# A change to a kernel

A Trainium2 kernel in raw Bass. Each change is traced through the code before it is run; then its result is given, and at the end why.

## The inputs

From the reference program:

~~~python
kernel_name = 'mk_vit_tower_d1_tok_img2048_r4_2ebb69'
~~~

The reference program's inputs, by name, type and shape:

~~~text
x: float32 [4, 1, 128, 128]
L0_tok_blocks: float32 [512, 64]
L0_attn_w_qkv: float32 [1536, 512]
L0_attn_w_proj: float32 [512, 512]
L0_attn_b_proj: float32 [512]
L0_ffn_up_weight: float32 [2048, 512]
L0_ffn_down_weight: float32 [512, 2048]
L0_ffn_up_scale: float32 [2048]
L0_ffn_down_scale: float32 [512]
L0_ffn_output_scale: float32 [1]
~~~

## The kernel

This version passes the check below. Parts that the changes do not touch are left out, as marked.

~~~python
import concourse.bass as bass
from concourse import mybir
from contextlib import ExitStack
P = 128
B, HW, K8 = 4, 128, 8
L = (HW // K8) ** 2
TOK = B * L
PIX = K8 * K8
C = 512
HD = 32
HID = 2048
CT = C // P
TT = TOK // P
TPB = L // P
ST = HID // P
CH = 4 * P
TPC = CH // P
NH = P // HD
G1 = P + NH
BIAS, ONE = 64, 96
XW = ONE + 2
HALF = 0.5
WARM = 5
LN_EPS = 1e-5
ATT_EPS = 1e-15
def vit_tower(nc, uf_t, uf_tok, blocks, blocks_t, w_qkv, w_proj, b_proj, w_up, w_down, up_scale, down_scale,
              out_scale, out):
    f32, f32r = mybir.dt.float32, mybir.dt.float32r
    ALU = mybir.AluOpType
    ACT = mybir.ActivationFunctionType
    with ExitStack() as ctx:
        def sb(name, shape, dt=f32):
            return ctx.enter_context(nc.sbuf_tensor(name, shape, dt))
        def early(*specs):
            with ExitStack() as short:
                return [short.enter_context(nc.sbuf_tensor(n, s, d)) for n, s, d in specs]
        def sem(name):
            return ctx.enter_context(nc.semaphore(name))
# ... lines 39 to 42 left out
        k_again, g_hi, g_lo, blk, uft, sq_junk = early(
            ("k_again", [P, 2, 4, C], f32), ("g_hi", [P, 2, C], f32r), ("g_lo", [P, 2, C], f32r),
            ("blk", [P, CT, PIX], f32), ("uft", [P, TT, PIX], f32), ("sq_junk", [P, TT, PIX], f32))
        _, _, kq_full = early(("k_too", [P, 2, 4, C], f32), ("g_too", [P, 4, C], f32), ("kq_full", [P, 2, C], f32))
        dn_raw = sb("dn_raw", [P, ST, C])
        q0_hi, q0_lo = early(("q0_hi", [P, CT, CH], f32r), ("q0_lo", [P, CT, CH], f32r))
        x2t1_hi, x2t1_lo = sb("x2t1_hi", [P, CT, CH], f32r), sb("x2t1_lo", [P, CT, CH], f32r)
# ... lines 50 to 52 left out
        u1, u2, ma, mb, xa, xa_hi, xa_lo = early(
            ("u1", [P, TOK], f32r), ("u2", [P, TOK], f32r), ("ma", [P, 2 * C], f32r), ("mb", [P, 2 * C], f32r),
            ("xa", [P, TT, XW], f32), ("xa_hi", [P, TT, XW], f32r), ("xa_lo", [P, TT, XW], f32r))
        x2 = sb("x2", [P, 2, C])
        up_sgn, dn_sgn = sb("up_sgn", [P, 2, CT, P], f32r), sb("dn_sgn", [P, 2, C], f32r)
# ... lines 58 to 62 left out
        at_lo = sb("at_lo", [P, 2, CT, P], f32r)
        h_sb = sb("h_sb", [P, TT, C])
        v_hi, v_lo = sb("v_hi", [P, CT, G1], f32r), sb("v_lo", [P, CT, G1], f32r)
        vk = sb("vk", [P, CT, G1])
        vk_hi, vk_lo = sb("vk_hi", [P, 2, CT, G1], f32r), sb("vk_lo", [P, 2, CT, G1], f32r)
        (bp_b,) = early(("bp_b", [P, C], f32))
        ds_b = sb("ds_b", [P, C])
        os_b = sb("os_b", [P, 1])
        us = sb("us", [P, ST])
        ident = sb("ident", [P, P])
        mean_w = sb("mean_w", [P, P])
        pick = sb("pick", [P, P])
        mask = sb("mask", [P, G1])
        sqb, sqa = sb("sqb", [P, CT]), sb("sqa", [P, TT])
        shift, sd0 = sb("shift", [P, 2]), sb("sd0", [P, 1])
        st1, mv1 = sb("st1", [P, TT, 6]), sb("mv1", [P, TT, 2])
        ve1, sd1, y1, t1, rs1, rr1, es1 = (sb(n, [P, TT]) for n in ("ve1", "sd1", "y1", "t1", "rs1", "rr1", "es1"))
        st2, mv2 = sb("st2", [P, TT, 6]), sb("mv2", [P, TT, 2])
        ve2, sd2, y2, t2, rs2 = (sb(n, [P, TT]) for n in ("ve2", "sd2", "y2", "t2", "rs2"))
        den, rden = sb("den", [P, 2, CT, NH]), sb("rden", [P, 2, CT, NH])
        ps = ctx.enter_context(nc.psum_tensor("ps", [P, 8, C], f32))
# ... lines 84 to 104 left out
            sem("m_done"), sem("m_hi"), sem("m_lo"), sem("m_dup"), sem("vh_done"), sem("vl_done"))
        kq_done, kq_hi, kq_lo = sem("kq_done"), sem("kq_hi"), sem("kq_lo")
        kq_copy, kq_plo = sem("kq_copy"), sem("kq_plo")
        g_done, gh_done, gl_done = sem("g_done"), sem("gh_done"), sem("gl_done")
        vk_done, vk_full, vkh_done, vkl_done = sem("vk_done"), sem("vk_full"), sem("vkh_done"), sem("vkl_done")
        out_done, att_done = sem("out_done"), sem("att_done")
        t_done, th_done, tl_done = sem("t_done"), sem("th_done"), sem("tl_done")
        wph_done, wpl_done = sem("wph_done"), sem("wpl_done")
        proj_done, h2_done, ve2_done, sd2_done, rs2_done, x2_done = (
            sem("proj_done"), sem("h2_done"), sem("ve2_done"), sem("sd2_done"), sem("rs2_done"), sem("x2_done"))
        upsgn_done, dnsgn_done, up_done, dn_done = sem("upsgn_done"), sem("dnsgn_done"), sem("up_done"), sem("dn_done")
        relu_done, hidh_done, hidl_done, acc_done, mul_done, fin_done = (
            sem("relu_done"), sem("hidh_done"), sem("hidl_done"), sem("acc_done"), sem("mul_done"), sem("fin_done"))
        fin_v = sem("fin_v")
        v_step = sem("v_step")
        order = [("kq", u) for u in range(4)] + [("M", 1), ("M", 2), ("kq", 4), ("kq", 5), ("G", 0), ("kq", 6), ("kq", 7),
                                                 ("G", 1), ("kq", 8), ("kq", 9), ("VK", 0), ("kq", 10), ("VK", 1)]
        order += [("kq", 11), ("kq", 12), ("out", 0), ("kq", 13), ("G", 2), ("out", 1), ("aT", 0), ("kq", 14),
                  ("kq", 15), ("G", 3), ("out", 2), ("VK", 2), ("aT", 1), ("out", 3), ("VK", 3), ("aT", 2),
                  ("proj", 0), ("aT", 3), ("proj", 1), ("ln", 0), ("proj", 2), ("xT", 0), ("ln", 1), ("proj", 3),
                  ("out", 4), ("xT", 1), ("ln", 2), ("out", 5), ("xT", 2), ("ln", 3), ("aT", 4), ("proj", 4),
                  ("xT", 3)]
        shared = [key for key in order if key[0] in ("G", "aT", "xT")]
        side = [[("ln", 4), ("aT", 5)], [("xT", 4)], []]
        for i in range(TPC + 1, TT):
            side += [[("proj", i), ("ln", i)], [("out", i + 1)] if i + 1 < TT else [], [("xT", i)]]
            side += [[("aT", i + 1)]] if i + 1 < TT else []
        ffn = [("up", 0), ("up", 1)] + [(kind, s + (kind == "up") * 2) for s in range(6) for kind in ("down", "up")]
        for step, more in zip(ffn, side):
            order += [step] + more
        turns = {key: n for n, key in enumerate([key for key in order if key[0] in ("aT", "xT")])}
        kq_bank = 3 * [0, 1, 2, 3] + [2, 3, 0, 1]
        def bank_of(kind, i):
            if (kind, i) in shared:
                return 4 + shared.index((kind, i)) % 2
            return 6 if kind == "aT" else 7
        def low_half_of(key):
            return (gl_done, key[1] + 1) if key[0] == "G" else (tl_done, turns[key] + 1)
        acc_bank = [[2, 3, 4, 5], [6, 7, 2, 3]]
        g_cols = [slice(g * P, (g + 1) * P) for g in range(CT)]
        x2t = [(x2t0_hi, x2t0_lo), (x2t1_hi, x2t1_lo)]
        three = [(0, 0), (0, 1), (1, 0)]
        qs, vs, gs, vks, wps, ats, xas, ks = (((q0_hi, q0_lo), (q1_hi, q1_lo)), (v_hi, v_lo), (g_hi, g_lo),
                                              (vk_hi, vk_lo), (wp_hi, wp_lo), (at_hi, at_lo), (xa_hi, xa_lo),
                                              (k_hi, k_lo))
        def is_k(u):
            return u < 4 or 8 <= u < 12
        def k_tile(u):
            return u if u < 4 else u - 4
        def out_banks(i):
            return 2 * (i % 2) if i < TPC + 2 else 6
        def proj_bank(i):
            return 6 + i % 2 if i <= TPC else 7
        def two_banks(first):
            return ps[:, first:first + 2, 0:2 * G1].rearrange("p a (g c) -> p a g c", g=2)
        block = ctx.enter_context(nc.Block())
        @block.sync
        def _(sp):
            w_v = w_qkv.rearrange("(t p) c -> p t c", p=P)
            sp.dma_start(blk[:], blocks.rearrange("(t p) j -> p t j", p=P)).then_inc(ld_blk, 16)
            sp.dma_start(bt[PIX:P, :], blocks_t).then_inc(ld_sq, 16)
            sp.dma_start(bt[0:PIX, :], blocks_t).then_inc(ld_bt, 16)
            for i, col in enumerate((C, 0, 2 * C)):
                for half in range(2):
                    rows = slice(2 * half, 2 * half + 2)
                    sp.dma_start(w_sb[:, rows, col:col + C], w_v[:, rows, col:col + C]).then_inc(ld_w[2 * i + half], 16)
                    if i == 0 and half == 0:
                        sp.dma_start(uf_raw[0:PIX, :], uf_t).then_inc(ld_uf, 16)
                        sp.dma_start(uf_raw[PIX:P, :], uf_t).then_inc(ld_uf, 16)
                if i == 0:
                    sp.dma_start(uft[:], uf_tok).then_inc(ld_uft, 16)
# ... lines 176 to 183 left out
            for i in range(4):
                cols = slice(i * HID // 4, (i + 1) * HID // 4)
                sp.dma_start(up_raw[:, :, cols], up_v[:, :, cols]).then_inc(ld_up[i], 16)
            sp.wait_ge(h_bias, TT)
            sp.dma_start(ds_b[:], down_scale.to_broadcast([P, C])).then_inc(ld_ds, 16)
            sp.wait_ge(vk_done, B)
# ... lines 190 to 193 left out
            out_v = out.rearrange("(t p) c -> p t c", p=P)
            for t in range(TPC):
                sp.wait_ge(fin_done, t + 1)
                sp.dma_start(out_v[:, t, :], h_sb[:, t, :]).then_inc(st_out, 16)
            for t, finished, count in ((4, fin_done, 5), (5, fin_done, 6), (6, fin_v, 1), (7, fin_v, 2)):
                sp.wait_ge(finished, count)
                sp.dma_start(out_v[:, t, :], h_sb[:, t, :]).then_inc(st_out, 16)
            sp.wait_ge(st_out, 16 * TT)
        @block.gpsimd
        def _(pool):
# ... lines 204 to 248 left out
            pool.wait_ge(ld_wp, 16)
            nc.gpsimd.tensor_scalar(wp_hi[:], wp_raw[:], 1.0, 0.0, ALU.mult, ALU.add).then_inc(wph_done, 1)
            pool.wait_ge(wph_done, 1)
            nc.gpsimd.tensor_tensor(wp_lo[:], wp_raw[:], wp_hi[:].bitcast(f32), ALU.subtract).then_inc(wpl_done, 1)
            pool.wait_ge(ld_bp, 16)
            def add_bias(tiles):
                for t in tiles:
                    pool.wait_ge(h_stat, t + 1)
                    nc.gpsimd.tensor_tensor(h_sb[:, t, :], h_sb[:, t, :], bp_b[:], ALU.add).then_inc(h_bias, 1)
# ... lines 258 to 274 left out
            pool.wait_ge(ld_os, 32)
            nc.gpsimd.tensor_scalar(ds_b[:], ds_b[:], os_b[:, 0:1], 0.0, ALU.mult, ALU.add).then_inc(ds_done, 1)
            for t in range(TPC + 2):
                pool.wait_ge(mul_done, t + 1)
                nc.gpsimd.tensor_tensor(h_sb[:, t, :], scaled[:, t % 2, :], h_sb[:, t, :], ALU.add).then_inc(fin_done, 1)
        @block.scalar
        def _(act):
# ... lines 282 to 294 left out
            def high_halves(a, b, cols, bank, done, count, hi, lo, dup):
                high_half(a, cols, bank, done, count, hi)
                duplicates(a, b, cols, bank, count, lo, dup)
            def high_half(a, cols, bank, done, count, hi):
                act.wait_ge(done, count)
                nc.scalar.activation(a[0:ONE + 1, cols], ps[0:ONE + 1, bank, :], ACT.Copy).then_inc(hi, 1)
            def duplicates(a, b, cols, bank, count, lo, dup):
                act.wait_ge(lo, count)
                nc.scalar.activation(b[BIAS:BIAS + 1, cols], ps[BIAS:BIAS + 1, bank, :], ACT.Copy).then_inc(dup, 1)
                nc.scalar.activation(a[PIX:P, cols], ps[0:PIX, bank, :], ACT.Copy).then_inc(dup, 1)
# ... lines 305 to 307 left out
            act.wait_ge(sqa_done, 1)
            for t in range(TT):
                act.wait_ge(h_done, t + 1)
                nc.scalar.activation(h_sb[:, t, :], ps[:, t % 3, :], ACT.Identity,
# ... lines 312 to 316 left out
            def sign_up(step, c):
                nc.scalar.activation(up_sgn[:, step % 2], up_raw[:, :, bass.ds(c * P, P)], ACT.Sign).then_inc(upsgn_done, 1)
            def sign_down(step, c):
                nc.scalar.activation(dn_sgn[:, step % 2], dn_raw[:, c, :], ACT.Sign).then_inc(dnsgn_done, 1)
            def relu(step, c, wait):
                act.wait_ge(up_done, wait)
                nc.scalar.activation(hid[:, step % 2, :], ps[:, step % 2, :], ACT.Relu,
                                     scale=us[:, bass.ds(c, 1)]).then_inc(relu_done, 1)
            for kind, i in order:
                if kind == "M" and i == 1:
                    duplicates(ma, mb, slice(C, 2 * C), 5, 2, m_lo, m_dup)
                elif kind == "M":
                    act.wait_ge(m_done, 3)
                    act.wait_ge(v_zero, 2)
                    nc.scalar.activation(v_hi[0:BIAS + 1, :, 0:P],
                                         ps[0:BIAS + 1, 6, :].rearrange("p (g c) -> p g c", g=CT),
                                         ACT.Copy).then_inc(vh_done, 1)
                elif kind == "kq":
                    act.wait_ge(kq_done, i + 1)
                    if is_k(i):
# ... lines 337 to 339 left out
                        dst = k_hi[:, t % 4, :]
                    else:
                        dst = qs[i // 8][0][:, i % 4, :]
                    nc.scalar.activation(dst, ps[:, kq_bank[i], :], ACT.Relu).then_inc(kq_hi, 1)
# ... lines 344 to 349 left out
                elif kind == "G":
# ... lines 351 to 353 left out
                    nc.scalar.activation(g_hi[0:XW, i % 2, :], ps[0:XW, bank_of("G", i), :],
                                         ACT.Copy).then_inc(gh_done, 1)
                elif kind == "VK":
                    act.wait_ge(vk_full, i + 1)
                    if i >= 2:
                        act.wait_ge(out_done, TPB * (i - 1))
                    nc.scalar.activation(vk_hi[:, i % 2], vk[:], ACT.Copy).then_inc(vkh_done, 1)
                elif kind in ("aT", "xT"):
                    n = turns[(kind, i)]
                    act.wait_ge(t_done, n + 1)
                    src = ps[:, bank_of(kind, i), :].rearrange("p (g c) -> p g c", g=CT)
                    if kind == "aT":
                        if i >= 2:
                            act.wait_ge(proj_done, i - 1)
                        dst = at_hi[:, i % 2]
                    else:
                        dst = x2t[i // TPC][0][:, :, (i % TPC) * P:(i % TPC + 1) * P]
                    nc.scalar.activation(dst, src, ACT.Copy).then_inc(th_done, 1)
                elif kind == "proj":
                    act.wait_ge(ve2_done, i + 1)
                    nc.scalar.activation(sd2[:, i:i + 1], ve2[:, i:i + 1], ACT.Sqrt).then_inc(sd2_done, 1)
                    if i == 3:
# ... lines 376 to 378 left out
                        sign_up(1, 1)
                        act.wait_ge(ld_os, 32)
                elif kind == "up":
                    relu(i, i, i + 1)
                    if i == 1:
                        act.wait_ge(ld_dn[0], 16)
                        sign_down(0, 0)
                        act.wait_ge(ld_up[1], 16)
                    if i == 6:
                        act.wait_ge(ld_up[2], 16)
                    sign_up(i + 2, i + 2)
                elif kind == "down":
                    if i >= 1:
                        act.wait_ge(dn_done, i)
                        act.wait_ge(ld_dn[1 if i < 5 else 2], 16)
                    sign_down(i + 1, i + 1)
            act.wait_ge(ld_up[3], 16)
            act.wait_ge(ld_dn[3], 16)
            for first, downs, pairs in ((0, 0, 3), (ST, ST - 1, 1)):
                with act.Fori(pairs, ST // 2 - 2) as pair:
                    for d in range(2):
                        s = 2 * pair + d
                        act.wait_ge(dn_done, s + downs)
                        sign_down(d + 1, s + 1)
                        relu(d, s + 2, s + (first + 3))
                        sign_up(d, s + 4)
                for d in range(2):
                    s = ST - 4 + d
                    act.wait_ge(dn_done, downs + s)
                    sign_down(d + 1, s + 1)
                    relu(d, s + 2, first + s + 3)
                    if first == 0:
                        sign_up(d, d)
                if first == 0:
                    for s in range(4):
                        down = ST - 2 + s
                        if s == 2:
                            act.wait_ge(acc_done, TPC)
                        else:
                            act.wait_ge(dn_done, down - (s == 3))
                        sign_down(down + 1, (down + 1) % ST)
                        relu(s, s, ST + s + 1)
                        sign_up(s, s + 2)
                else:
                    act.wait_ge(dn_done, 2 * ST - 3)
                    sign_down(1, ST - 1)
        @block.vector
        def _(dve):
            steps = [0]
            def chain(ins):
                steps[0] += 1
                ins.then_inc(v_step, 1)
                dve.wait_ge(v_step, steps[0])
            def rsqrt(y, t, ve, sd, rs):
                chain(nc.vector.reciprocal(y, sd))
                chain(nc.vector.tensor_tensor(t, y, y, ALU.mult))
                chain(nc.vector.tensor_tensor(t, t, ve, ALU.mult))
                chain(nc.vector.tensor_scalar(t, t, -0.5, 1.5, ALU.mult, ALU.add))
                return nc.vector.tensor_tensor(rs, y, t, ALU.mult)
            nc.vector.memset(u2[PIX:P, :].bitcast(f32), 0.0).then_inc(u2_zero, 1)
            dve.wait_ge(u2_zero, 1)
            nc.vector.memset(u2[BIAS:BIAS + 1, :].bitcast(f32), 1.0).then_inc(u2_set, 1)
            nc.vector.memset(u2[ONE:ONE + 1, :].bitcast(f32), 1.0).then_inc(u2_set, 1)
            dve.wait_ge(sqb_done, CT)
            dve.wait_ge(ba_zero, 1)
            for col in (BIAS, ONE):
                nc.vector.tensor_copy(ba[:, :, col], sqb[:]).then_inc(ba_sq, 1)
            dve.wait_ge(ld_bt, 16)
            nc.vector.tensor_scalar(bt[0:PIX, :], bt[0:PIX, :], -HALF, None, ALU.add).then_inc(bt_mid, 1)
            mean = [ps[:, 7, n * P:(n + 1) * P].unsqueeze(1).to_broadcast([P, CT, P]) for n in range(2)]
            dve.wait_ge(mean_done, 1)
            nc.vector.tensor_tensor(bc0[:], ba[:], mean[0], ALU.subtract).then_inc(bc0_done, 1)
            dve.wait_ge(ld_uf, 32)
            nc.vector.tensor_scalar(u1[:], uf_raw[:], -HALF, None, ALU.add).then_inc(u1_hi, 1)
            dve.wait_ge(mean_done, 2)
# ... lines 454 to 461 left out
            dve.wait_ge(uft_mid, 1)
            chain(nc.vector.scalar_tensor_tensor(sq_junk[:], uft[:], 1.0 / PIX, uft[:], op0=ALU.mult, op1=ALU.mult))
            nc.vector.reduce_sum(sqa[:], sq_junk[:], mybir.AxisListType.X).then_inc(sqa_done, 1)
            def m_low(i):
                dve.wait_ge(m_hi, i + 1)
                dve.wait_ge(mb_zero, 1)
                cols = slice(i * C, (i + 1) * C)
                nc.vector.tensor_tensor(mb[0:ONE + 1, cols], ps[0:ONE + 1, 4 + i, :], ma[0:ONE + 1, cols].bitcast(f32),
                                        ALU.subtract).then_inc(m_lo, 1)
            for t in range(TT):
                dve.wait_ge(h_out, t + 1)
                nc.vector.bn_stats(st1[:, t, :], h_sb[:, t, :]).then_inc(h_stat, 1)
            m_low(0)
            dve.wait_ge(h_stat, TT)
            for t in range(TT):
                last = nc.vector.bn_aggr(mv1[:, t, :], st1[:, t, :])
            chain(last)
            nc.vector.tensor_scalar(ve1[:], mv1[:, :, 1], LN_EPS, None, ALU.add).then_inc(ve1_done, 1)
            def features():
                dve.wait_ge(sd1_done, 1)
                dve.wait_ge(ve1_done, 1)
                chain(rsqrt(y1[:], t1[:], ve1[:], sd1[:], rs1[:]))
                chain(nc.vector.tensor_tensor(rr1[:], rs1[:], rs1[:], ALU.mult))
                dve.wait_ge(xa_zero, 1)
                nc.vector.tensor_tensor(xa[:, :, 0:PIX], uft[:], rr1[:].unsqueeze(2).to_broadcast([P, TT, PIX]),
                                        ALU.mult)
                nc.vector.tensor_copy(xa[:, :, BIAS], rr1[:])
                chain(nc.vector.tensor_copy(xa[:, :, ONE], rs1[:]))
                nc.vector.scalar_tensor_tensor(es1[:], ve1[:], ATT_EPS, rs1[:], op0=ALU.mult, op1=ALU.mult)
                chain(nc.vector.tensor_copy(xa_hi[:], xa[:]))
                nc.vector.tensor_tensor(xa_lo[:], xa[:], xa_hi[:].bitcast(f32), ALU.subtract).then_inc(xa_done, 1)
            def hidden(slot, relu_wait, hi_wait):
                dve.wait_ge(relu_done, relu_wait)
                nc.vector.tensor_copy(hid_hi[:, slot, :], hid[:, slot, :]).then_inc(hidh_done, 1)
                dve.wait_ge(hidh_done, hi_wait)
                nc.vector.tensor_tensor(hid_lo[:, slot, :], hid[:, slot, :], hid_hi[:, slot, :].bitcast(f32),
                                        ALU.subtract).then_inc(hidl_done, 1)
            def scale_sums(chunk, i):
                t = chunk * TPC + i
                dve.wait_ge(acc_done, t + 1)
                if t == 0:
                    dve.wait_ge(ds_done, 1)
                if t >= 2:
                    dve.wait_ge(fin_done, t - 1)
                nc.vector.tensor_tensor(scaled[:, i % 2, :], ps[:, acc_bank[chunk][i], :], ds_b[:],
                                        ALU.mult).then_inc(mul_done, 1)
            features()
            m_low(1)
            for kind, i in order:
                if kind == "M" and i == 2:
                    dve.wait_ge(vh_done, 1)
                    nc.vector.tensor_tensor(v_lo[0:BIAS + 1, :, 0:P],
                                            ps[0:BIAS + 1, 6, :].rearrange("p (g c) -> p g c", g=CT),
                                            v_hi[0:BIAS + 1, :, 0:P].bitcast(f32), ALU.subtract).then_inc(vl_done, 1)
                elif kind == "kq" and i < 8:
                    dve.wait_ge(kq_hi, i + 1)
                    if is_k(i):
                        t = k_tile(i)
                        dst, hi = k_lo[:, t % 4, :], k_hi[:, t % 4, :]
                    else:
                        hi, dst = (half[:, i % 4, :] for half in qs[i // 8])
                    nc.vector.scalar_tensor_tensor(dst, ps[:, i % 4, :], 0.0, hi.bitcast(f32), op0=ALU.max,
                                                   op1=ALU.subtract).then_inc(kq_lo, 1)
                elif kind == "G":
                    dve.wait_ge(gh_done, i + 1)
                    nc.vector.tensor_tensor(g_lo[0:XW, i % 2, :], ps[0:XW, bank_of("G", i), :],
                                            g_hi[0:XW, i % 2, :].bitcast(f32), ALU.subtract).then_inc(gl_done, 1)
                elif kind == "VK":
                    dve.wait_ge(vk_done, i + 1)
                    if i == 0:
                        dve.wait_ge(mask_set, 2 * NH)
                    else:
                        dve.wait_ge(vkl_done, i)
                    nc.vector.tensor_tensor(vk[:].rearrange("p (a g) c -> p a g c", a=2), two_banks(6),
                                            mask[:].unsqueeze(1).unsqueeze(1).to_broadcast([P, 2, 2, G1]),
                                            ALU.mult).then_inc(vk_full, 1)
                    if i < 2:
                        dve.wait_ge(vkh_done, i + 1)
                        nc.vector.tensor_tensor(vk_lo[:, i % 2], vk[:], vk_hi[:, i % 2].bitcast(f32),
                                                ALU.subtract).then_inc(vkl_done, 1)
                elif kind == "out":
                    dve.wait_ge(out_done, i + 1)
                    if i == 0:
                        dve.wait_ge(wpl_done, 1)
                    else:
                        dve.wait_ge(att_done, 2 * i)
                    o = two_banks(out_banks(i))
                    chain(nc.vector.tensor_scalar(den[:, i % 2].rearrange("p (a g) h -> p a g h", a=2), o[:, :, :, P:G1],
                                                  es1[:, i:i + 1], None, ALU.add))
                    chain(nc.vector.reciprocal(rden[:, i % 2], den[:, i % 2]))
                    if i >= 2:
                        dve.wait_ge(t_done, turns[("aT", i - 2)] + 1)
                    for a in range(2):
                        nc.vector.tensor_tensor(
                            att[:, i % 2, a * 2 * P:(a + 1) * 2 * P].rearrange("p (g h d) -> p g h d", g=2, h=NH),
                            o[:, a, :, 0:P].rearrange("p g (h d) -> p g h d", h=NH),
                            rden[:, i % 2, 2 * a:2 * a + 2, :].unsqueeze(3).to_broadcast([P, 2, NH, HD]),
                            ALU.mult).then_inc(att_done, 1)
                elif kind in ("aT", "xT"):
                    n = turns[(kind, i)]
                    dve.wait_ge(th_done, n + 1)
                    src = ps[:, bank_of(kind, i), :].rearrange("p (g c) -> p g c", g=CT)
                    if kind == "aT":
                        dst, hi = at_lo[:, i % 2], at_hi[:, i % 2]
                    else:
                        cols = slice((i % TPC) * P, (i % TPC + 1) * P)
                        dst, hi = x2t[i // TPC][1][:, :, cols], x2t[i // TPC][0][:, :, cols]
                    nc.vector.tensor_tensor(dst, src, hi.bitcast(f32), ALU.subtract).then_inc(tl_done, 1)
                elif kind == "proj":
                    dve.wait_ge(proj_done, i + 1)
                    dve.wait_ge(h_bias, i + 1)
                    nc.vector.tensor_tensor(h_sb[:, i, :], ps[:, proj_bank(i), :], h_sb[:, i, :],
                                            ALU.add).then_inc(h2_done, 1)
                    dve.wait_ge(h2_done, i + 1)
                    chain(nc.vector.bn_stats(st2[:, i, :], h_sb[:, i, :]))
                    chain(nc.vector.bn_aggr(mv2[:, i, :], st2[:, i, :]))
                    nc.vector.tensor_scalar(ve2[:, i:i + 1], mv2[:, i, 1:2], LN_EPS, None,
                                            ALU.add).then_inc(ve2_done, 1)
                elif kind == "ln":
                    dve.wait_ge(sd2_done, i + 1)
                    one = slice(i, i + 1)
                    rsqrt(y2[:, one], t2[:, one], ve2[:, one], sd2[:, one], rs2[:, one]).then_inc(rs2_done, 1)
                    dve.wait_ge(rs2_done, i + 1)
                    if i == 0:
                        dve.wait_ge(kq_done, 16)
                    if i >= 2:
                        dve.wait_ge(t_done, turns[("xT", i - 2)] + 1)
                    nc.vector.tensor_scalar(x2[:, i % 2, :], h_sb[:, i, :], mv2[:, i, 0:1], rs2[:, i:i + 1],
                                            ALU.subtract, ALU.mult).then_inc(x2_done, 1)
                elif kind == "up":
                    if i >= 2:
                        dve.wait_ge(dn_done, i - 1)
                    hidden(i % 2, i + 1, i + 1)
            for chunk, downs, pairs in ((0, 0, 3), (1, ST - 1, 1)):
                first = chunk * ST
                with dve.Fori(pairs, ST // 2 - 1) as pair:
                    for d in range(2):
                        s = 2 * pair + d
                        dve.wait_ge(dn_done, s + (downs + 1))
                        hidden(d, s + (first + 3), s + (first + 3))
                if chunk == 0:
                    for s in range(4):
                        if s == 1:
                            dve.wait_ge(acc_done, TPC)
                        else:
                            dve.wait_ge(dn_done, ST - 1 if s == 0 else ST + s - 2)
                        hidden(s % 2, ST + s + 1, ST + s + 1)
                        if s < 2:
                            scale_sums(0, 2 * s)
                            scale_sums(0, 2 * s + 1)
                else:
                    for i in range(TPC):
                        scale_sums(1, i)
                    for i in (2, 3):
                        t = TPC + i
                        dve.wait_ge(mul_done, t + 1)
                        nc.vector.tensor_tensor(h_sb[:, t, :], scaled[:, i % 2, :], h_sb[:, t, :],
                                                ALU.add).then_inc(fin_v, 1)
        @block.tensor
        def _(pe):
# ... lines 622 to 638 left out
            def centred(i):
                col = (C, 0, 2 * C)[i]
                for t in range(CT):
                    if t % 2 == 0:
                        pe.wait_ge(ld_w[2 * i + t // 2], 16)
                    last = mm(ps[:, 4 + i, :], bc[:, t, :], w_sb[:, t, col:col + C], start=(t == 0), stop=(t == CT - 1))
                last.then_inc(m_done, 1)
# ... lines 646 to 650 left out
            pe.wait_ge(u2_set, 2)
            for t in range(TT):
                if t >= 3:
                    pe.wait_ge(h_out, t - 2)
# ... lines 655 to 657 left out
            centred(1)
            def up(step, chunk, wait):
                pe.wait_ge(upsgn_done, wait)
                for t in range(CT):
                    for part in range(2):
                        last = mm(ps[:, step % 2, :], up_sgn[:, step % 2, t, :], x2t[chunk][part][:, t, :],
                                  start=(part == 0 and t == 0), stop=(part == 1 and t == CT - 1))
                last.then_inc(up_done, 1)
            def down(step, chunk, wait, begin=False, end=False):
                pe.wait_ge(dnsgn_done, wait)
                pe.wait_ge(hidl_done, wait)
                for i in range(TPC):
                    if begin and chunk == 1 and i == 2:
                        pe.wait_ge(mul_done, 1)
                    if begin and chunk == 1 and i == 3:
                        pe.wait_ge(mul_done, 2)
                    for part, half in enumerate((hid_hi, hid_lo)):
                        last = mm(ps[:, acc_bank[chunk][i], :], half[:, step % 2, i * P:(i + 1) * P],
                                  dn_sgn[:, step % 2, :], start=(begin and part == 0), stop=(end and part == 1))
                    if end:
                        last.then_inc(acc_done, 1)
                if not end:
                    last.then_inc(dn_done, 1)
            for kind, i in order:
                if kind == "M":
                    if i == 2:
                        centred(2)
                elif kind == "kq":
                    if i < 4:
                        pe.wait_ge(h_out, TT)
                    elif i < 12:
                        pe.wait_ge(kq_lo, i - 3)
                    elif i < 14:
                        pe.wait_ge(kq_copy, i - 9)
                    else:
                        pe.wait_ge(att_done, 2)
                    if i in (0, 4):
                        pe.wait_ge(m_dup, 2 if i == 0 else 4)
                    if is_k(i):
                        t = k_tile(i)
                        cols = slice(t * P, (t + 1) * P)
                        mm(ps[:, kq_bank[i], :], u1[:, cols], ma[:, 0:C], start=True, stop=False)
                        mm(ps[:, kq_bank[i], :], u2[:, cols], mb[:, 0:C], start=False, stop=True).then_inc(kq_done, 1)
                    else:
                        chans = slice(C + (i % 4) * P, C + (i % 4 + 1) * P)
                        chunk = i // 8
                        cols = slice(chunk * CH, (chunk + 1) * CH)
                        mm(ps[:, kq_bank[i], :], ma[:, chans], u1[:, cols], start=True, stop=False)
                        mm(ps[:, kq_bank[i], :], mb[:, chans], u2[:, cols], start=False, stop=True).then_inc(kq_done, 1)
                elif kind == "G":
                    n = shared.index((kind, i))
                    if i == 0:
                        pe.wait_ge(xa_done, 1)
                        pe.wait_ge(m_dup, 4)
                    if n >= 2:
                        pe.wait_ge(*low_half_of(shared[n - 2]))
                    pe.wait_ge(kq_lo if i < 2 else kq_plo, (2, 4, 2, 4)[i])
                    for n in range(TPB):
                        t = i * TPB + n
                        for j, (a, b) in enumerate(three):
                            last = mm(ps[0:XW, bank_of("G", i), :], xas[a][:, t, :], ks[b][:, t % 4, :],
                                      start=(n == 0 and j == 0), stop=(n == TPB - 1 and j == 2))
                    last.then_inc(g_done, 1)
                elif kind == "VK":
                    if i == 0:
                        pe.wait_ge(vl_done, 1)
                        pe.wait_ge(v_one, 1)
                        pe.wait_ge(bc_done, 1)
                    else:
                        pe.wait_ge(vk_full, i)
                    pe.wait_ge(gl_done, i + 1)
                    o = two_banks(6)
                    for g in range(CT):
                        for j, (a, b) in enumerate(three):
                            last = mm(o[:, g // 2, g % 2, :], gs[a][0:XW, i % 2, g_cols[g]], vs[b][0:XW, g, :],
                                      start=(j == 0), stop=(j == 2))
                    last.then_inc(vk_done, 1)
                elif kind == "out":
                    b_i = i // TPB
                    pe.wait_ge(vkl_done, b_i + 1)
                    if i == 0:
                        pe.wait_ge(kq_lo, 8)
                    elif i == TPC:
                        pe.wait_ge(kq_plo, 8)
                    if i < 3:
                        pe.wait_ge(kq_copy, (2, 6, 8)[i])
                    elif i < TPC + 2:
                        pe.wait_ge(att_done, 2 * (i - 1))
                    else:
                        pe.wait_ge(h2_done, i)
                        pe.wait_ge(tl_done, turns[("aT", i - 1)] + 1)
                    o = two_banks(out_banks(i))
                    for g in range(CT):
                        for j, (a, b) in enumerate(three):
                            last = mm(o[:, g // 2, g % 2, :], qs[i // TPC][a][:, g, (i % TPC) * P:(i % TPC + 1) * P],
                                      vks[b][:, b_i % 2, g, :], start=(j == 0), stop=(j == 2))
                    last.then_inc(out_done, 1)
                elif kind in ("aT", "xT"):
                    if (kind, i) in shared:
                        pe.wait_ge(*low_half_of(shared[shared.index((kind, i)) - 2]))
                    elif kind == "aT":
                        pe.wait_ge(h2_done, i)
                    elif i < TT - 1:
                        pe.wait_ge(att_done, 2 * (i + 2))
                    if kind == "aT":
                        pe.wait_ge(att_done, 2 * (i + 1))
                        pe.wait_ge(ident_set, 1)
                        src = att[:, i % 2, :]
                    else:
                        pe.wait_ge(x2_done, i + 1)
                        src = x2[:, i % 2, :]
                    for g in range(CT):
                        last = nc.tensor.transpose(ps[:, bank_of(kind, i), g_cols[g]], src[:, g_cols[g]], ident[:])
                    last.then_inc(t_done, 1)
                elif kind == "proj":
                    if i < 2:
                        pe.wait_ge(vk_full, B)
                        pe.wait_ge(wpl_done, 1)
                    elif i <= TPC:
                        pe.wait_ge(h2_done, i - 1)
                    else:
                        pe.wait_ge(tl_done, turns[("xT", i - 1)] + 1)
                    pe.wait_ge(tl_done, turns[("aT", i)] + 1)
                    for g in range(CT):
                        for j, (a, b) in enumerate(three):
                            last = mm(ps[:, proj_bank(i), :], ats[a][:, i % 2, g, :], wps[b][:, g, :],
                                      start=(g == 0 and j == 0), stop=(g == CT - 1 and j == 2))
                    last.then_inc(proj_done, 1)
                elif kind == "up":
                    if i < 2:
                        pe.wait_ge(att_done, 2 * (TPC + 1))
                        pe.wait_ge(tl_done, turns[("xT", TPC - 1)] + 1)
                    else:
                        pe.wait_ge(relu_done, i - 1)
                    up(i, 0, i + 1)
                elif kind == "down":
                    if i == 0:
                        pe.wait_ge(att_done, 2 * (TPC + 2))
                    down(i, 0, i + 1, begin=(i == 0))
            for chunk, pairs in ((0, 3), (1, 1)):
                first = chunk * ST
                with pe.Fori(pairs, ST // 2 - 1) as pair:
                    for d in range(2):
                        s = 2 * pair + d
                        down(d, chunk, s + (first + 1))
                        pe.wait_ge(relu_done, s + (first + 1))
                        up(d, chunk, s + (first + 3))
                if chunk == 0:
                    pe.wait_ge(tl_done, len(turns))
                    for n in range(4):
                        step = ST - 2 + n
                        down(step, step // ST, step + 1, begin=(step == ST), end=(step == ST - 1))
                        pe.wait_ge(relu_done, ST + n - 1)
                        up(n, 1, ST + n + 1)
                else:
                    down(0, 1, 2 * ST - 1)
                    down(1, 1, 2 * ST, end=True)
def kernel(x, L0_tok_blocks, L0_attn_w_qkv, L0_attn_w_proj, L0_attn_b_proj, L0_ffn_up_weight, L0_ffn_down_weight,
           L0_ffn_up_scale, L0_ffn_down_scale, L0_ffn_output_scale):
# ... lines 817 to 822 left out
    uf_t = patches.transpose(2, 4, 0, 1, 3).reshape(PIX, TOK)
    uf_tok = patches.transpose(0, 1, 3, 2, 4).reshape(TT, P, PIX).transpose(1, 0, 2)
    arrays = {
        "uf_t": uf_t,
# ... lines 827 to 833 left out
        "w_down": np.asarray(L0_ffn_down_weight).T,
        "up_scale": np.asarray(L0_ffn_up_scale).reshape(ST, P).T,
        "down_scale": np.asarray(L0_ffn_down_scale).reshape(1, C),
        "out_scale": np.asarray(L0_ffn_output_scale).reshape(1, 1),
# ... lines 838 to 840 left out
    ins = [nc.dram_tensor(k, v.shape, mybir.dt.float32, kind="ExternalInput").ap() for k, v in arrays.items()]
    out = nc.dram_tensor("out", (TOK, C), mybir.dt.float32, kind="ExternalOutput").ap()
    vit_tower(nc, *ins, out)
    r = run_bass_kernel_spmd(nc, [arrays], core_ids=[0])
    return np.asarray(r.results[0]["out"]).reshape(B, L, C)
~~~

## The check

Each version is built for the chip and then run in the instruction-level simulator with its race detector on. The run must end, and the outputs must be finite and agree with the reference within bounds. A version can fail by a data race, a semaphore race, a deadlock, NaN or inf, wrong values, a read of memory that it has not written, or a refusal by the build. The simulator fills memory that was never written with NaN and refuses most reads of bytes that still belong to an earlier tile.

## Change 1, to the kernel above

~~~diff
--- before.py
+++ after.py
@@ -120,16 +120,15 @@
         order = [("kq", u) for u in range(4)] + [("M", 1), ("M", 2), ("kq", 4), ("kq", 5), ("G", 0), ("kq", 6), ("kq", 7),
                                                  ("G", 1), ("kq", 8), ("kq", 9), ("VK", 0), ("kq", 10), ("VK", 1)]
         order += [("kq", 11), ("kq", 12), ("out", 0), ("kq", 13), ("G", 2), ("out", 1), ("aT", 0), ("kq", 14),
-                  ("kq", 15), ("G", 3), ("out", 2), ("VK", 2), ("aT", 1), ("out", 3), ("VK", 3), ("aT", 2),
-                  ("proj", 0), ("aT", 3), ("proj", 1), ("ln", 0), ("proj", 2), ("xT", 0), ("ln", 1), ("proj", 3),
-                  ("out", 4), ("xT", 1), ("ln", 2), ("out", 5), ("xT", 2), ("ln", 3), ("aT", 4), ("proj", 4),
-                  ("xT", 3)]
+                  ("kq", 15), ("G", 3), ("aT", 1), ("out", 2), ("VK", 2), ("out", 3), ("aT", 2), ("proj", 0),
+                  ("VK", 3), ("ln", 0), ("proj", 1), ("aT", 3), ("xT", 0), ("ln", 1), ("proj", 2), ("ln", 2),
+                  ("proj", 3), ("xT", 1), ("ln", 3), ("xT", 2), ("out", 4), ("xT", 3)]
         shared = [key for key in order if key[0] in ("G", "aT", "xT")]
-        side = [[("ln", 4), ("aT", 5)], [("xT", 4)], []]
-        for i in range(TPC + 1, TT):
+        side = [[], [("aT", 4)]]
+        for i in range(TPC, TT):
             side += [[("proj", i), ("ln", i)], [("out", i + 1)] if i + 1 < TT else [], [("xT", i)]]
             side += [[("aT", i + 1)]] if i + 1 < TT else []
-        ffn = [("up", 0), ("up", 1)] + [(kind, s + (kind == "up") * 2) for s in range(6) for kind in ("down", "up")]
+        ffn = [("up", 0), ("up", 1)] + [(kind, s + (kind == "up") * 2) for s in range(8) for kind in ("down", "up")]
         for step, more in zip(ffn, side):
             order += [step] + more
         turns = {key: n for n, key in enumerate([key for key in order if key[0] in ("aT", "xT")])}
@@ -152,9 +151,11 @@
         def k_tile(u):
             return u if u < 4 else u - 4
         def out_banks(i):
-            return 2 * (i % 2) if i < TPC + 2 else 6
+            return 2 * (i % 2) if i <= TPC else 6
+        def vk_banks(i):
+            return 6 if i < B - 1 else 0
         def proj_bank(i):
-            return 6 + i % 2 if i <= TPC else 7
+            return 6 + i % 2 if i < TPC else 7
         def two_banks(first):
             return ps[:, first:first + 2, 0:2 * G1].rearrange("p a (g c) -> p a g c", g=2)
         block = ctx.enter_context(nc.Block())
@@ -394,7 +395,7 @@
                     sign_down(i + 1, i + 1)
             act.wait_ge(ld_up[3], 16)
             act.wait_ge(ld_dn[3], 16)
-            for first, downs, pairs in ((0, 0, 3), (ST, ST - 1, 1)):
+            for first, downs, pairs in ((0, 0, 4), (ST, ST - 1, 1)):
                 with act.Fori(pairs, ST // 2 - 2) as pair:
                     for d in range(2):
                         s = 2 * pair + d
@@ -431,8 +432,11 @@
                 dve.wait_ge(v_step, steps[0])
             def rsqrt(y, t, ve, sd, rs):
                 chain(nc.vector.reciprocal(y, sd))
-                chain(nc.vector.tensor_tensor(t, y, y, ALU.mult))
-                chain(nc.vector.tensor_tensor(t, t, ve, ALU.mult))
+                if ve.shape[1] == 1:
+                    chain(nc.vector.scalar_tensor_tensor(t, y, ve, y, op0=ALU.mult, op1=ALU.mult))
+                else:
+                    chain(nc.vector.tensor_tensor(t, y, y, ALU.mult))
+                    chain(nc.vector.tensor_tensor(t, t, ve, ALU.mult))
                 chain(nc.vector.tensor_scalar(t, t, -0.5, 1.5, ALU.mult, ALU.add))
                 return nc.vector.tensor_tensor(rs, y, t, ALU.mult)
             nc.vector.memset(u2[PIX:P, :].bitcast(f32), 0.0).then_inc(u2_zero, 1)
@@ -532,7 +536,7 @@
                         dve.wait_ge(mask_set, 2 * NH)
                     else:
                         dve.wait_ge(vkl_done, i)
-                    nc.vector.tensor_tensor(vk[:].rearrange("p (a g) c -> p a g c", a=2), two_banks(6),
+                    nc.vector.tensor_tensor(vk[:].rearrange("p (a g) c -> p a g c", a=2), two_banks(vk_banks(i)),
                                             mask[:].unsqueeze(1).unsqueeze(1).to_broadcast([P, 2, 2, G1]),
                                             ALU.mult).then_inc(vk_full, 1)
                     if i < 2:
@@ -592,7 +596,7 @@
                     if i >= 2:
                         dve.wait_ge(dn_done, i - 1)
                     hidden(i % 2, i + 1, i + 1)
-            for chunk, downs, pairs in ((0, 0, 3), (1, ST - 1, 1)):
+            for chunk, downs, pairs in ((0, 0, 4), (1, ST - 1, 1)):
                 first = chunk * ST
                 with dve.Fori(pairs, ST // 2 - 1) as pair:
                     for d in range(2):
@@ -725,8 +729,10 @@
                         pe.wait_ge(bc_done, 1)
                     else:
                         pe.wait_ge(vk_full, i)
+                    if i == B - 1:
+                        pe.wait_ge(att_done, 2 * (TPC - 1))
                     pe.wait_ge(gl_done, i + 1)
-                    o = two_banks(6)
+                    o = two_banks(vk_banks(i))
                     for g in range(CT):
                         for j, (a, b) in enumerate(three):
                             last = mm(o[:, g // 2, g % 2, :], gs[a][0:XW, i % 2, g_cols[g]], vs[b][0:XW, g, :],
@@ -741,8 +747,10 @@
                         pe.wait_ge(kq_plo, 8)
                     if i < 3:
                         pe.wait_ge(kq_copy, (2, 6, 8)[i])
-                    elif i < TPC + 2:
-                        pe.wait_ge(att_done, 2 * (i - 1))
+                    elif i == 3:
+                        pe.wait_ge(att_done, 4)
+                    elif i == TPC:
+                        pe.wait_ge(vk_full, B)
                     else:
                         pe.wait_ge(h2_done, i)
                         pe.wait_ge(tl_done, turns[("aT", i - 1)] + 1)
@@ -771,10 +779,10 @@
                     last.then_inc(t_done, 1)
                 elif kind == "proj":
                     if i < 2:
-                        pe.wait_ge(vk_full, B)
+                        pe.wait_ge(vk_full, B - 1)
                         pe.wait_ge(wpl_done, 1)
                     elif i <= TPC:
-                        pe.wait_ge(h2_done, i - 1)
+                        pe.wait_ge(h2_done, i if i == TPC else i - 1)
                     else:
                         pe.wait_ge(tl_done, turns[("xT", i - 1)] + 1)
                     pe.wait_ge(tl_done, turns[("aT", i)] + 1)
@@ -792,9 +800,9 @@
                     up(i, 0, i + 1)
                 elif kind == "down":
                     if i == 0:
-                        pe.wait_ge(att_done, 2 * (TPC + 2))
+                        pe.wait_ge(att_done, 2 * TPC)
                     down(i, 0, i + 1, begin=(i == 0))
-            for chunk, pairs in ((0, 3), (1, 1)):
+            for chunk, pairs in ((0, 4), (1, 1)):
                 first = chunk * ST
                 with pe.Fori(pairs, ST // 2 - 1) as pair:
                     for d in range(2):
~~~

### Trace

1. The hunks in order.
 - `order`: aT, out, VK, proj, ln and xT entries are reshuffled. `shared` (banks 4 and 5) and `turns` (t_done, th_done, tl_done) follow from it.
 - `side`: it now starts with two lists, and its loop starts at TPC. `ffn` uses `range(8)` instead of `range(6)`.
 - `out_banks`, new `vk_banks`, `proj_bank`: VK 3 goes to banks 0-1, out 5 to banks 6-7, proj 4 to bank 7.
 - ACT, DVE and PE `Fori` first pair for chunk 0: 3 becomes 4.
 - `rsqrt`: one `scalar_tensor_tensor` replaces two ops when `ve` has one column.
 - VK on DVE and PE: banks from `vk_banks`; PE adds a wait on att_done 6 for VK 3.
 - out waits: out 3 on att_done 4, out 4 on vk_full 4.
 - proj waits: vk_full 3 for proj 0 and 1; h2_done 4 for proj 4.
 - down 0: att_done 8 instead of 12.

2. Shared banks. The new `shared` is G0, G1, G2, aT0, G3, aT1, aT2, aT3, xT0, xT1, xT2, xT3, on banks 4, 5, 4, 5 and so on. Each entry waits for the low half of the entry two places earlier, which is the previous user of the same bank. For example aT1 (bank 5) waits for aT0's tl_done, and aT2 (bank 4) waits for gl_done 4 from G3. The low half is the last read of the bank and follows the high half through th_done or gh_done, so no overlap remains on banks 4 and 5.

3. Does aT1 before out 2 harm `att` or `at`? aT1 reads `att[:, 1, :]` after att_done 4, which is out 1. out 2 writes slot 0 after `turns[("aT", 0)] + 1` = 1, and out 3 writes slot 1 after t_done 2. ACT's aT2 overwrites `at_hi` slot 0 after proj_done 1. PE issues proj 0 after transpose aT2, and proj 0 needs only tl_done 1, vk_full 3 and wpl_done, so ACT's block there is released.

4. Banks 0-1 for VK 3. The earlier user is out 2. PE executes `pe.wait_ge(att_done, 2 * (TPC - 1))` = 6, so both of out 2's reads have ended. DVE then reads banks 0-1 through `two_banks(vk_banks(i))` and raises vk_full to 4. out 4 writes banks 0-1 after vk_full 4. up 0 writes bank 0 after att_done 10, which is out 4. The chain is ordered at each link.

5. Does the VK 3 placement block? On DVE the sequence is VK2, out3, aT2, proj0, VK3. Before overwriting `vk`, DVE waits for vkl_done 3, whose producer for i >= 2 is in left-out lines on the Pool side; it can start once ACT's VK 2 has raised vkh_done. ACT's VK 3 waits for out_done 4, and out 3 precedes VK 3 on PE. No cycle appears in the printed lines.

6. Banks 6 and 7. proj 0 and 1 wait for vk_full 3, so VK 2 has been read; VK 3 no longer lies there. proj 2 (bank 6) waits for h2_done 1 and proj 3 (bank 7) for h2_done 2. aT4 (bank 6) waits for h2_done 4. proj 4 (bank 7) waits for h2_done 4, so proj 3 has been read. out 5 (6-7) waits for h2_done 5 and aT4's tl_done. xT4 (bank 7) waits for att_done 12, and aT5 (bank 6) for att_done 12 as well. These close.

7. down 0 accumulates in banks 2-5. Banks 2-3 were last read by out 3, and att_done 8 covers that. Banks 4-5 were last read for xT2 and xT3, and up 0 has already waited for xT3's tl_done on the same engine. Ordered.

8. `scalar_tensor_tensor(t, y, ve, y)`: `ve` is `ve2[:, one]`, shape [P, 1], a legal fp32 per-partition scalar, as the Trainium skill (VectorE: DVE Perf Modes) allows. The result y*ve*y equals the old product up to rounding. `chain` waits on v_step afterwards, and ve2 was already waited for through sd2_done. `ve1[:]` has 8 columns and keeps the old branch.

9. Lengths of `ffn` and `side`, because `zip(ffn, side)` stops at the shorter. Old `side`: 3 + 4 (i=5) + 4 (i=6) + 3 (i=7) = 14; old `ffn`: 2 + 12 = 14, equal.
 New `side`: 2 lists; i=4, 5, 6 give 3 + 1 each, so 12; i=7 gives 3. The total is 17. New `ffn`: 2 + 16 = 18. The entries run up0, up1, down0, up2, ..., up8, down7, up9. Index 16 is down7, paired with xT7. Index 17, `("up", 9)`, is dropped from `order`. Does anything else issue up 9?

10. The loops after `order` start at pair 4, so s = 8, and assume ups 0..9 done. State after the static part without up 9:
 - PE issued up 0..8 and down 0..7: up_done reaches 9, dn_done 8.
 - ACT made relu 0..8: relu_done 9. sign_up reached chunk 10: upsgn_done 11, taking chunk 0's call from the left-out lines before `sign_up(1, 1)`. sign_down 0..8: dnsgn_done 9.
 - DVE made `hidden` 0..8: hidl_done 9.

11. First loop trip, s = 8.
 - PE: `down(d, chunk, s + (first + 1))` waits for dnsgn_done 9 and hidl_done 9, both met; dn_done becomes 9. relu_done 9 is met. `up(d, chunk, s + (first + 3))` waits for upsgn_done 11, met; up_done becomes 10.
 - ACT: dn_done 8 is met; sign_down raises dnsgn_done to 10. `relu(d, s + 2, s + (first + 3))` waits for up_done 11. It stands at 10.
 - DVE: dn_done 9 is met; `hidden(d, s + (first + 3), ...)` waits for relu_done 11. It stands at 9.
 - PE, d = 1, s = 9: `down` waits for hidl_done 10. It stands at 9.

12. Can any of the three be released? up_done is raised only by PE's `up`, which lies behind the hidl_done 10 wait. hidl_done is raised only by DVE's `hidden`, behind relu_done 11. relu_done is raised only by ACT's `relu`, behind up_done 11. Neither SP nor Pool is seen to increment these in printed code. The three engines wait on each other for ever, on every schedule.

13. Remaining order entries: ln 2 waits for xT0's t_done, ln 3 for xT1's, and both transposes precede them on PE. out 4 sits before xT3 and its `att` slot 0 is free after aT2's t_done. SBUF aliases in left-out lines cannot be checked; the printed ones (`x2` over `u1` after kq_done 16) hold.

14. Weighing: the reshuffled banks and waits are ordered as printed, while the lost `("up", 9)` leaves every counter one short of what the loops need. The forecast is a hang in the first trip of the chunk 0 loops, with PE on hidl_done 10, ACT on up_done 11 and DVE on relu_done 11.

Verdict before the run: it deadlocks (chance of passing: 3 in 100).

### Result

The version deadlocked.

~~~text
DeadlockException: Deadlock detected!
simulate(): machine quiescent with 29 timeline(s) still parked — deadlock:
  core 0 I-1067: parked on SemWait { wait: SyncWait { sync_type: semaphore, id: 201, ant_name: Some("relu_done"), wait_mode: sem_ge_reg, wait_value: None, wait_reg: Some("DVE_tmp_1064") }, receive_overhead_ns: 7 }
  core 0 I-1905: parked on SemWait { wait: SyncWait { sync_type: semaphore, id: 203, ant_name: Some("hidl_done"), wait_mode: sem_ge_reg, wait_value: None, wait_reg: Some("PE_tmp_1901") }, receive_overhead_ns: 29 }
  core 0 I-206: parked on SemWait { wait: SyncWait { sync_type: semaphore, id: 205, ant_name: Some("mul_done"), wait_mode: sem_ge_imm, wait_value: Some(1), wait_reg: None }, receive_overhead_ns: 35 }
[cut]
~~~

## Trying a fix

Steps 9 to 12 found this fault. DVE's register wait on `relu_done` (I-1067) and PE's on `hidl_done` (I-1905) are the loop waits; `mul_done` 1 (I-206) starves behind them; the message is cut. The repair must give `("up", 9)` its missing eighteenth list.

~~~diff
--- before.py
+++ after.py
@@ -130,5 +130,5 @@
             side += [[("aT", i + 1)]] if i + 1 < TT else []
         ffn = [("up", 0), ("up", 1)] + [(kind, s + (kind == "up") * 2) for s in range(8) for kind in ("down", "up")]
-        for step, more in zip(ffn, side):
+        for step, more in zip(ffn, side + [[]]):
             order += [step] + more
         turns = {key: n for n, key in enumerate([key for key in order if key[0] in ("aT", "xT")])}
~~~

With 18 lists, up 9 follows xT 7 and raises up_done, relu_done and hidl_done to 10 and upsgn_done to 12, as loops starting at s = 8 require. Earlier order entries keep their sequence. `sign_up(11, 11)` likely lies within `ld_up[2]`. The remaining risk is a later race hidden by the hang, or `ld_dn[2]` not covering chunk 8, whose load is left out. Passing is likely. Chance of passing: 87 in 100.

The patched version passed the check.

The run confirms that up 9 was the missing work and the check found no later race behind the hang; the patched version was not run on a chip. The patch cures the fault: it adds no wait beyond those that come with up 9 and gives up no part of the change. No other printed place needs mending. The forecast guessed at left-out `ld_dn` lines; the pass raised nothing against chunk 8. No hunk was tested alone.

## Why change 1 failed

The rule comes from Python: `zip` stops at the shorter list and drops the rest without an error. Before the change the line was harmless, since both lists had 14 entries and the loops started at the pair after the last one.

A chip would hang too: the Trainium skill on debugging hangs lists unsatisfiable semaphore waits as a cause of hangs (not run).

The trace in hindsight. The forecast of a deadlock was right. Step 9 decided it and step 11 carried the counts to the circle; both hold.

One overstatement, in step 14: "leaves every counter one short". dn_done at 8 and dnsgn_done at 9 are the same as with up 9. upsgn_done is 11 instead of 12, yet meets the first trip's wait for 11. Those short at the circle are up_done, relu_done and hidl_done. A slip in step 4: it says "both of out 2's reads", but DVE reads those banks three times. The first read, for `den`, is chained ahead of the two that raise att_done, so the ordering found there holds.

Step 10 took chunk 0's sign call from left-out lines, and steps 5 and 13 left Pool code and aliases open. The patched version passes with the reordered banks and the new `rsqrt` together, since its repair touches only the `zip` line.

To carry over. When a change alters either of two lists joined by `zip`, recount both lengths, and check that the last entry kept matches the step and counter values from which the following loops start.
